# A change to a kernel

A Trainium2 kernel in raw Bass. Each change is traced through the code before it is run; then its result is given, and at the end why.

## The inputs

From the reference program:

~~~python
kernel_name = 'mk_xattn_ffn_d1_seqx_r4_b780c4'
~~~

The reference program's inputs, by name, type and shape:

~~~text
x: float32 [1, 2048, 256]
ctx_1024: float32 [1, 1601, 256]
L0_xattn_Wq: float32 [256, 256]
L0_xattn_bq: float32 [256]
L0_xattn_Wk: float32 [256, 256]
L0_xattn_bk: float32 [256]
L0_xattn_Wv: float32 [256, 256]
L0_xattn_bv: float32 [256]
L0_xattn_Wo: float32 [256, 256]
L0_xattn_bo: float32 [256]
L0_ffn_w1: float32 [1024, 256]
L0_ffn_b1: float32 [1024]
L0_ffn_w2: float32 [256, 1024]
L0_ffn_b2: float32 [256]
~~~

## The kernel

This version passes the check below. Parts that the changes do not touch are left out, as marked.

~~~python
from contextlib import ExitStack
import numpy as np
import concourse.bass as bass
from concourse import mybir
F32 = mybir.dt.float32
BF16 = mybir.dt.bfloat16
ALU = mybir.AluOpType
ACT = mybir.ActivationFunctionType
AX = mybir.AxisListType
P = 128
D = 256
DC = D // P
T = 2048
S = 1601
F = 1024
FB = F // P
BANK = 512
TOPK = 32
ROUNDS = TOPK // 8
TILES = T // P
PAIRS = TILES // 2
SB = -(-S // P)
S_LAST = S - (SB - 1) * P
SC = -(-S // BANK)
CHUNKS = [(c * BANK, min(BANK, S - c * BANK)) for c in range(SC)]
QUADS = [(g, min(g + 4, SB)) for g in range(0, SB, 4)]
NT = len(QUADS)
DV = D + 1
SCALE = float(D) ** -0.5
EPS = 1e-5
LOWEST = -3.4028234e38
MAGIC = 12582912.0
PIECE = 50
PIECES = S // PIECE
CAND = 8 * PIECES
TURNS = 1 + 2 + NT + 4 + 1 + NT
RESULTS = 1 + 1 + 2 + 4
LOOP = (2, PAIRS - 2)
LAST_ROUND = PAIRS + 2
class Count:
    def __init__(self, per_round):
        self.per_round, self.before, self.loop = per_round, 0, None
    def next(self):
        n = self.before
        self.before += 1
        return n if self.loop is None else (self.loop - LOOP[0]) * self.per_round + n
    def enter(self, register):
        self.loop, self.entry = register, self.before
    def leave(self):
        assert self.before == self.entry + self.per_round
        self.loop = None
        self.before = self.entry + self.per_round * (LOOP[1] - LOOP[0])
def rounds(engine, do_round, counts=()):
    for r in range(LOOP[0]):
        do_round(r, r)
    with engine.Fori(LOOP[0], LOOP[1]) as r:
        for c in counts:
            c.enter(r)
        do_round(r, LOOP[0])
        for c in counts:
            c.leave()
    for r in range(LOOP[1], LAST_ROUND):
        do_round(r, r)
def build(nc, x, ctx, Wq, bq, Wk, bk, Wv, bv, Wo, bo, w1, b1, w2, b2, out):
# ... lines 65 to 67 left out
    with ExitStack() as stack:
        def sb(name, shape, dt=F32):
            return stack.enter_context(nc.sbuf_tensor(name, shape, dt))
        def sem(name):
            return stack.enter_context(nc.semaphore(name))
        score = [stack.enter_context(nc.psum_tensor(f"score{c}", [P, BANK], F32)) for c in range(SC)]
        turn = [stack.enter_context(nc.psum_tensor(f"turn{c}", [P, BANK], F32)) for c in range(2)]
        result = [stack.enter_context(nc.psum_tensor(f"result{c}", [P, BANK], F32)) for c in range(2)]
        prep = turn + result
        W4 = {n: sb(f"w_{n}", [P, DC, D]) for n in "qkvo"}
        WT = {n: sb(f"wt_{n}", [P, DC, D]) for n in "qko"}
# ... lines 79 to 88 left out
        b2_bc = sb("b2_bc", [P, D])
# ... lines 90 to 92 left out
        wmean = sb("wmean", [P, 2])
        winv = sb("winv", [P, 2])
        minus_half = sb("minus_half", [P, 2])
        minus_one = sb("minus_one", [P, 2])
# ... lines 97 to 124 left out
        x_res = sb("x_res", [P, 2, D])
        x2 = sb("x2", [P, 2, D])
        ln2_part = sb("ln2_part", [P, 2, 6])
        ln2_mv = sb("ln2_mv", [P, 2, 2])
        cen = sb("cen", [P, 2, D])
        cen_max = sb("cen_max", [P, 2])
        row1 = sb("row1", [P, 12, 2])
        y1 = sb("y1", [P, 2, D])
        y1T = sb("y1T", [P, DC, 2 * P], BF16)
        g = sb("g", [P, 2, F])
        g_sq = sb("g_sq", [P, F], BF16)
        g_ssq = sb("g_ssq", [P, 2])
        g_max = sb("g_max", [P, 2])
        row2 = sb("row2", [P, 8, 2])
        y2 = sb("y2", [P, 2, F])
        y2T = sb("y2T", [P, FB, 2 * P], BF16)
        x2b = sb("x2b", [P, 2, D])
        o_sb = sb("o_sb", [P, 2, D])
        wqk_in, wvo_in, ctx_in, wff_in, bias_in = (sem(n) for n in ("wqk_in", "wvo_in", "ctx_in", "wff_in", "bias_in"))
        x_in_done, stored = sem("x_in_done"), sem("stored")
        x_res_in = [sem("x_res_in_0"), sem("x_res_in_1")]
        bv_spread, doubt_cleared = sem("bv_spread"), sem("doubt_cleared")
        const_ready, ident_ready = sem("const_ready"), sem("ident_ready")
        prep_ready, prep_taken = sem("prep_ready"), sem("prep_taken")
        wsum_ready, ternary_ready, wscale_step = sem("wsum_ready"), sem("ternary_ready"), sem("wscale_step")
        ln1_step, ln1_row, xn_ready, q_ready = sem("ln1_step"), sem("ln1_row"), sem("xn_ready"), sem("q_ready")
        s_ready, s_copied, cand_ready, max_ready = sem("s_ready"), sem("s_copied"), sem("cand_ready"), sem("max_ready")
        topk_step, settle_step, general_step = sem("topk_step"), sem("settle_step"), sem("general_step")
        e_ready, masked, p_ready = sem("e_ready"), sem("masked"), sem("p_ready")
        turned, turn_taken, xn_turned = sem("turned"), sem("turn_taken"), sem("xn_turned")
        result_ready, result_taken = sem("result_ready"), sem("result_taken")
        x2_step, xb_ready, bo_ready = sem("x2_step"), sem("xb_ready"), sem("bo_ready")
        row1_step, y1_ready, x2b_ready = sem("row1_step"), sem("y1_ready"), sem("x2b_ready")
        g_ready, g_sq_ready, g_max_ready = sem("g_ready"), sem("g_sq_ready"), sem("g_max_ready")
        row2_step, y2_ready = sem("row2_step"), sem("y2_ready")
        JOB_WQK = 0
        JOB_CTX = JOB_WQK + 2
        NCTX = -(-SB // 2)
        JOB_K = JOB_CTX + NCTX
        JOB_MEAN = JOB_K + SC * DC
        JOB_Q0 = JOB_MEAN + 1
        JOB_WO = JOB_Q0 + 2
        JOB_WVO = JOB_WO + 1
        JOB_BVO = JOB_WVO + 1
        JOB_VO = JOB_BVO + 1
        JOB_W1 = JOB_VO + NCTX
        JOB_W2 = JOB_W1 + 4
        PREPS = JOB_W2 + 4
        PREPS_BVO = JOB_BVO + 1 - 2
        ROW1, ROW2, X2S = 13, 8, 5
        def taken_h(j, u):
            last = isinstance(j, int) and j == PAIRS - 1
            return j * RESULTS + (4 if last else 5) + 2 * u
        def taken_out(j, u):
            last = isinstance(j, int) and j == PAIRS - 1
            return j * RESULTS + (7 if last else 9) + u
        waits_passed = {"pool": sem("pool_waits_passed"), "dve": sem("dve_waits_passed")}
        def wait_apart(engine, semaphore, value):
            engine.wait_ge(semaphore, value)
            if not isinstance(value, int):
                engine.sem_inc(waits_passed["pool" if engine.engine == nc.gpsimd.engine else "dve"], 1)
        block = stack.enter_context(nc.Block())
        @block.sync
        def _(sp):
            def w_load(n, W, s):
                sp.dma_start(W4[n][:, :, :], W.rearrange("(c p) d -> p c d", p=P)).then_inc(s, 16)
# ... lines 191 to 207 left out
            def load_x(j):
                for u in range(2):
                    sp.wait_ge(xn_ready, j * 2 + u - 1)
                    sp.dma_start(x_in[:, u, :], x_rows[bass.ds((j * 2 + u) * P, P), :]).then_inc(x_in_done, 16)
            def load_residual(t, u):
                sp.wait_ge(x2_step, (t - 2) * X2S + 2)
                sp.dma_start(x_res[:, u, :], x_rows[bass.ds(t * P, P), :]).then_inc(x_res_in[u], 16)
            load_x(1)
            def do_round(r, stage):
                if stage + 2 < PAIRS:
                    load_x(r + 2)
                if 1 <= stage < PAIRS:
                    load_residual(r * 2 + 1, 1)
                if stage >= 2:
                    for u in range(2):
                        sp.wait_ge(result_taken, taken_out(r - 2, u))
                        sp.dma_start(out_rows[bass.ds(((r - 2) * 2 + u) * P, P), :], o_sb[:, u, :]).then_inc(stored, 16)
                if stage + 1 < PAIRS:
                    load_residual(r * 2 + 2, 0)
# ... lines 227 to 229 left out
        def _(pool):
            pool.memset(ident[:, :], 0.0).then_inc(ident_ready, 1)
            pool.wait_ge(ident_ready, 1)
            pool.affine_select(out=ident[:, :], in_=ident[:, :], compare_op=ALU.not_equal, fill=1.0,
                               base=0, pattern=[[-1, P]], channel_multiplier=1).then_inc(ident_ready, 1)
            pool.memset(minus_half[:, :], -0.5).then_inc(const_ready, 1)
            pool.memset(minus_one[:, :], -1.0).then_inc(const_ready, 1)
            pool.memset(magic_col[:, :], MAGIC).then_inc(const_ready, 1)
            pool.memset(unmagic_col[:, :], -MAGIC).then_inc(const_ready, 1)
            pool.memset(ones[:, :], 1.0).then_inc(const_ready, 1)
            pool.memset(vo[:, :, D:DV], 1.0).then_inc(const_ready, 1)
# ... lines 241 to 244 left out
            pool.dma_start(b1_bc[:, :], b1.partition_broadcast(P)).then_inc(bias_in, 16)
            pool.dma_start(b2_bc[:, :], b2.partition_broadcast(P)).then_inc(bias_in, 16)
            pool.wait_ge(const_ready, 6)
            def normalise(j):
                wait_apart(pool, ln1_step, (j + 1) * 4)
                pool.tensor_scalar(ln1_r[:, 0, :], ln1_mv[:, :, 1], EPS, None, ALU.add).then_inc(ln1_row, 1)
                pool.wait_ge(ln1_row, j * 2 + 1)
                pool.tensor_tensor(ln1_r[:, 1, :], ln1_r[:, 0, :], minus_half[:, :], ALU.pow).then_inc(ln1_row, 1)
                wait_apart(pool, ln1_row, j * 2 + 2)
                for u in range(2):
                    pool.tensor_scalar(xn[:, u, :], x_in[:, u, :], ln1_mv[:, u, 0:1], ln1_r[:, 1, u:u + 1],
                                       ALU.subtract, ALU.mult).then_inc(xn_ready, 1)
            def residual(t, u):
                pool.wait_ge(x_res_in[u], (t // 2 + 1) * 16 if isinstance(t, int) else t * 8 + (16 - 8 * u))
                pool.tensor_tensor(x_res[:, u, :], x_res[:, u, :], bo_bc[:, :], ALU.add).then_inc(xb_ready, 1)
            def row_scales_1(j):
                mean_var, base = ln2_mv, j * ROW1
                wait_apart(pool, x2_step, (j + 1) * 2 * X2S)
                n = [0]
                def step(ins):
                    ins.then_inc(row1_step, 1)
                    n[0] += 1
                    wait_apart(pool, row1_step, base + n[0])
                ve, r1, r1s, vn, vne, r2, rr, z, zc, iz, sc, dq = (row1[:, k, :] for k in range(12))
                var = mean_var[:, :, 1]
                step(pool.tensor_scalar(ve, var, EPS, None, ALU.add))
                step(pool.tensor_tensor(r1, ve, minus_half[:, :], ALU.pow))
                step(pool.tensor_tensor(r1s, r1, r1, ALU.mult))
                step(pool.tensor_tensor(vn, r1s, var, ALU.mult))
                step(pool.tensor_scalar(vne, vn, EPS, None, ALU.add))
                step(pool.tensor_tensor(r2, vne, minus_half[:, :], ALU.pow))
                step(pool.tensor_tensor(rr, r1, r2, ALU.mult))
                step(pool.tensor_tensor(z, rr, cen_max[:, :], ALU.mult))
                step(pool.tensor_scalar(zc, z, 1e-5, None, ALU.max))
                step(pool.tensor_tensor(iz, zc, minus_one[:, :], ALU.pow))
                step(pool.tensor_scalar(iz, iz, 127.0, None, ALU.mult))
                step(pool.tensor_tensor(sc, iz, rr, ALU.mult))
                step(pool.tensor_scalar(dq, zc, 1.0 / 127.0, wmean[:, 0:1], ALU.mult, ALU.mult))
            def quantise_1(j):
                for u in range(2):
                    pool.tensor_scalar(y1[:, u, :], cen[:, u, :], row1[:, 10, u:u + 1], MAGIC,
                                       ALU.mult, ALU.add).then_inc(y1_ready, 1)
            def keep_residual(j):
                for u in range(2):
                    pool.tensor_tensor(x2b[:, u, :], x2[:, u, :], b2_bc[:, :], ALU.add).then_inc(x2b_ready, 1)
            def row_scales_2(j):
                base = j * ROW2
                pool.wait_ge(g_sq_ready, (j + 1) * 2)
                wait_apart(pool, g_max_ready, (j + 1) * 2)
                n = [0]
                def step(ins):
                    ins.then_inc(row2_step, 1)
                    n[0] += 1
                    wait_apart(pool, row2_step, base + n[0])
                ms, r, z, zc, iz, iz2, sc, dq = (row2[:, k, :] for k in range(8))
                step(pool.tensor_scalar(ms, g_ssq[:, :], 1.0 / F, EPS, ALU.mult, ALU.add))
                step(pool.tensor_tensor(r, ms, minus_half[:, :], ALU.pow))
                step(pool.tensor_tensor(z, r, g_max[:, :], ALU.mult))
                step(pool.tensor_scalar(zc, z, 1e-5, None, ALU.max))
                step(pool.tensor_tensor(iz, zc, minus_one[:, :], ALU.pow))
                step(pool.tensor_scalar(iz2, iz, 127.0, None, ALU.mult))
                step(pool.tensor_tensor(sc, iz2, r, ALU.mult))
                step(pool.tensor_scalar(dq, zc, 1.0 / 127.0, wmean[:, 1:2], ALU.mult, ALU.mult))
            normalise(0)
            pool.wait_ge(prep_ready, JOB_Q0 + 1)
            normalise(1)
            pool.wait_ge(wscale_step, 2)
            pool.wait_ge(bias_in, 6 * 16)
            pool.wait_ge(prep_taken, PREPS_BVO)
            pool.tensor_tensor(bo_bc[:, :], bo_bc[:, :], bvo_bc[:, :], ALU.add).then_inc(bo_ready, 1)
            pool.wait_ge(bo_ready, 1)
            residual(0, 0)
            def do_round(r, stage):
                if stage + 2 < PAIRS:
                    pool.wait_ge(xn_turned, r + 1)
                    normalise(r + 2)
                if 2 <= stage:
                    row_scales_2(r - 2)
                if 1 <= stage <= PAIRS:
                    row_scales_1(r - 1)
                    quantise_1(r - 1)
                if stage < PAIRS:
                    residual(r * 2 + 1, 1)
                if 1 <= stage <= PAIRS:
                    if stage >= 2:
                        pool.wait_ge(result_taken, taken_out(r - 2, 1))
                    keep_residual(r - 1)
                if stage + 1 < PAIRS:
                    residual(r * 2 + 2, 0)
            rounds(pool, do_round)
        @block.scalar
        def _(act):
            def taken(n, dst, src, **how):
                act.wait_ge(prep_ready, n + 1)
                act.activation(dst, src, ACT.Identity, **how).then_inc(prep_taken, 1)
            def bank(n):
                return prep[n % 4]
            def copy_scores(t, u, c):
                at, n = CHUNKS[c]
                act.wait_ge(s_ready, t * SC + c + 1)
                act.activation(s_sb[:, u, at:at + n], score[c][:, 0:n], ACT.Copy).then_inc(s_copied, 1)
            act.wait_ge(const_ready, 6)
            for k, n in enumerate("kq"):
                taken(JOB_WQK + k, WT[n][:, :, :], bank(JOB_WQK + k)[:, :].rearrange("p (c o) -> p c o", c=DC))
            for k in range(NCTX):
                n = min(2 * P, S - 2 * k * P)
                src = bank(JOB_CTX + k)[:, :].rearrange("p (c s) -> p c s", c=DC)[:, :, 0:n]
                taken(JOB_CTX + k, ctxT[:, :, 2 * k * P:2 * k * P + n], src)
            act.wait_ge(bias_in, 6 * 16)
            for k in range(SC * DC):
                (at, n), o = CHUNKS[k // DC], k % DC
                taken(JOB_K + k, kT[:, o, at:at + n], bank(JOB_K + k)[:, 0:n], bias=bk_col[:, o:o + 1])
            taken(JOB_Q0, xnT[:, :, :], bank(JOB_Q0)[:, :].rearrange("p (c t) -> p c t", c=DC))
            act.wait_ge(prep_ready, JOB_Q0 + 2)
            for o in range(DC):
                act.activation(qT[:, o, :], bank(JOB_Q0 + 1)[:, o * 2 * P:(o + 1) * 2 * P], ACT.Identity,
# ... lines 361 to 380 left out
            turns = Count(TURNS)
            def take_turn(dst, cols, parts=1, bias=None):
                k = turns.before % 2
                act.wait_ge(turned, turns.next() + 1)
                src = turn[k][0:dst.shape[0], 0:cols]
                if parts > 1:
                    src = src.rearrange("p (b n) -> p b n", b=parts)
                if bias is None:
                    act.activation(dst, src, ACT.Copy).then_inc(turn_taken, 1)
                else:
                    act.activation(dst, src, ACT.Identity, bias=bias).then_inc(turn_taken, 1)
            def take_weights(q):
                lo, hi = QUADS[q]
                rows = P if hi < SB else S_LAST
                take_turn(pT[0:rows, lo * P:hi * P], (hi - lo) * P)
            def exp_all(t, u):
                act.wait_ge(max_ready, t + 1)
                act.activation(e_all[:, u, :], s_sb[:, u, :], ACT.Exp, bias=neg_max[:, u:u + 1],
                               scale=SCALE).then_inc(e_ready, 1)
            def do_round(r, stage):
                if 1 <= stage < PAIRS:
                    act.wait_ge(p_ready, r * 2)
                    for c in range(SC):
                        copy_scores(r * 2 + 1, 1, c)
                if stage < PAIRS:
                    exp_all(r * 2, 0)
                if 1 <= stage <= PAIRS:
                    take_weights(0)
                    take_weights(1)
                if stage + 1 < PAIRS:
                    take_turn(xnT[:, :, :], 2 * D, DC)
                if 1 <= stage <= PAIRS:
                    take_weights(2)
                if stage + 1 < PAIRS:
                    for o in range(DC):
                        take_turn(qT[:, o, :], 2 * P, 1, bq_col[:, o:o + 1])
                if 1 <= stage <= PAIRS:
                    take_weights(3)
                if stage >= 2:
                    for u in range(2):
                        act.wait_ge(result_taken, taken_h(r - 2, u))
                        act.activation(g[:, u, :], g[:, u, :], ACT.Gelu).then_inc(g_ready, 1)
                    for u in range(2):
                        act.wait_ge(g_ready, (r - 2) * 2 + u + 1)
                        if u or stage >= 3:
                            act.wait_ge(g_sq_ready, (r - 2) * 2 + u)
                        act.activation(g_sq[:, :], g[:, u, :], ACT.Square,
                                       accum_out=g_ssq[:, u:u + 1]).then_inc(g_sq_ready, 1)
                if stage + 1 < PAIRS:
                    act.wait_ge(p_ready, r * 2 + 1)
                    for c in range(SC):
                        copy_scores(r * 2 + 2, 0, c)
                if stage < PAIRS:
                    exp_all(r * 2 + 1, 1)
                    for q in range(NT):
                        take_weights(q)
                if stage >= 2:
                    act.wait_ge(row2_step, (r - 1) * ROW2)
                    for u in range(2):
                        act.activation(y2[:, u, :], g[:, u, :], ACT.Identity, scale=row2[:, 6, u:u + 1],
                                       bias=magic_col[:, 0:1]).then_inc(y2_ready, 1)
                    for u in range(2):
                        for h in range(2):
                            take_turn(y2T[:, h * 4:h * 4 + 4, u * P:(u + 1) * P], BANK, 4, unmagic_col[:, 0:1])
                if 1 <= stage <= PAIRS:
                    take_turn(y1T[:, :, :], 2 * D, DC, unmagic_col[:, 0:1])
            rounds(act, do_round, [turns])
        @block.vector
        def _(dve):
            def ln1_part_stats(j):
                dve.wait_ge(x_in_done, (j + 1) * 32)
                for u in range(2):
                    dve.bn_stats(ln1_part[:, u, :], x_in[:, u, :]).then_inc(ln1_step, 1)
            def ln1_stats(j):
                for u in range(2):
                    wait_apart(dve, ln1_step, j * 4 + u + 1)
                    dve.bn_aggr(ln1_mv[:, u, :], ln1_part[:, u, :]).then_inc(ln1_step, 1)
            def candidates(t, u):
                wait_apart(dve, s_copied, (t + 1) * SC)
                for k in range(PIECES):
                    end = (k + 1) * PIECE if k < PIECES - 1 else S
                    ins = dve.max(cand[:, u, 8 * k:8 * k + 8], s_sb[:, u, k * PIECE:end])
                ins.then_inc(cand_ready, 1)
            TOPK_STEPS = 2 * ROUNDS - 1
            def best_8(t, u, k):
                if k == 0:
                    wait_apart(dve, cand_ready, t + 1)
                else:
                    wait_apart(dve, topk_step, t * TOPK_STEPS + 2 * k)
                dve.max(best[:, k, :], cand_left[:, :] if k else cand[:, u, :]).then_inc(topk_step, 1)
                if k == 0:
                    dve.wait_ge(topk_step, t * TOPK_STEPS + 1)
                    dve.tensor_scalar(neg_max[:, u:u + 1], best[:, 0, 0:1], -SCALE, None,
                                      ALU.mult).then_inc(max_ready, 1)
            def drop_8(t, u, k):
                wait_apart(dve, topk_step, t * TOPK_STEPS + 2 * k + 1)
                dve.match_replace(cand_left[:, :], best[:, k, :], cand_left[:, :] if k else cand[:, u, :],
                                  LOWEST).then_inc(topk_step, 1)
            SETTLE_STEPS = 8
            def settled(t, n):
                dve.wait_ge(settle_step, t * SETTLE_STEPS + n)
            def count_kept(t, u):
                least = best[:, ROUNDS - 1, 7:8]
                dve.wait_ge(topk_step, (t + 1) * TOPK_STEPS)
                dve.tensor_scalar(cand_ge[:, :], cand[:, u, :], least, 0.0, ALU.is_ge, ALU.add,
                                  accum_out=counts[:, 0:1]).then_inc(settle_step, 1)
                dve.wait_ge(settle_step, t * SETTLE_STEPS + 1)
                dve.tensor_scalar(cand_ge[:, 0:PIECES], cand[:, u, 7:CAND:8], least, 0.0, ALU.is_ge, ALU.add,
                                  accum_out=counts[:, 1:2]).then_inc(settle_step, 1)
            def doubts(t):
                settled(t, 2)
                dve.scalar_tensor_tensor(doubt[:, 0:1], counts[:, 0:1], float(TOPK), counts[:, 1:2], ALU.subtract,
                                         ALU.add).then_inc(settle_step, 1)
            def doubts_in_row(t):
                settled(t, 3)
                dve.transpose(doubt_row[:, 0:32], doubt[:, :]).then_inc(settle_step, 1)
            def gather_doubts(t):
                settled(t, 4)
                for k in range(1, 4):
                    dve.tensor_copy(doubt_row[0:1, 32 * k:32 * k + 32],
                                    doubt_row[32 * k:32 * k + 1, 0:32]).then_inc(settle_step, 1)
            def largest_doubt(t, u):
                settled(t, 7)
                dve.tensor_reduce(doubtful[:, u:u + 1], doubt_row[0:1, :], AX.X, ALU.max).then_inc(settle_step, 1)
            def weigh(t, u):
                dve.wait_ge(e_ready, t + 1)
                dve.scalar_tensor_tensor(e_all[:, u, :], s_sb[:, u, :], best[:, ROUNDS - 1, 7:8], e_all[:, u, :],
                                         ALU.is_ge, ALU.mult).then_inc(masked, 1)
                wait_apart(dve, settle_step, (t + 1) * SETTLE_STEPS)
                left = dve.value_load(doubtful[0:1, u:u + 1], min_val=0, max_val=2 * CAND)
                with dve.If(left > 0):
                    dve.sem_clear(general_step)
                    for k in range(ROUNDS):
                        src = s_left[:, :] if k else s_sb[:, u, :]
                        if k:
                            dve.wait_ge(general_step, 2 * k)
                        dve.max(best_of_all[:, :], src).then_inc(general_step, 1)
                        dve.wait_ge(general_step, 2 * k + 1)
                        dve.match_replace(s_left[:, :], best_of_all[:, :], src, LOWEST).then_inc(general_step, 1)
                    dve.wait_ge(general_step, 2 * ROUNDS)
                    dve.wait_ge(masked, t + 1)
                    dve.scalar_tensor_tensor(e_all[:, u, :], s_left[:, :], LOWEST, e_all[:, u, :], ALU.is_equal,
                                             ALU.mult).then_inc(general_step, 1)
                    dve.wait_ge(general_step, 2 * ROUNDS + 1)
                with dve.Else():
                    pass
                dve.wait_ge(masked, t + 1)
                dve.sem_inc(p_ready, 1)
            results = Count(RESULTS)
            def take_result():
                k, n = results.before % 2, results.next() + 1
                dve.wait_ge(result_ready, n)
                return result[k], n
            def attended(t, u, n):
                base = t * X2S
                if n == 0:
                    x2_bank[0], x2_bank[1] = take_result()
                    dve.wait_ge(xb_ready, t + 1)
                    dve.reciprocal(inv_sum[:, u:u + 1], x2_bank[0][:, D:DV]).then_inc(x2_step, 1)
                if n == 1:
                    if not isinstance(t, int) or t >= 2:
                        dve.wait_ge(x2b_ready, t - u)
                    dve.wait_ge(x2_step, base + 1)
                    dve.scalar_tensor_tensor(x2[:, u, :], x2_bank[0][:, 0:D], inv_sum[:, u:u + 1], x_res[:, u, :],
                                             ALU.mult, ALU.add).then_inc(result_taken, 1)
                if n == 2:
                    dve.wait_ge(result_taken, x2_bank[1])
                    dve.bn_stats(ln2_part[:, u, :], x2[:, u, :]).then_inc(x2_step, 1)
                if n == 3:
                    wait_apart(dve, x2_step, base + 2)
                    dve.bn_aggr(ln2_mv[:, u, :], ln2_part[:, u, :]).then_inc(x2_step, 1)
                if n == 4:
                    dve.wait_ge(x2_step, base + 3)
                    dve.tensor_scalar(cen[:, u, :], x2[:, u, :], ln2_mv[:, u, 0:1], None,
                                      ALU.subtract).then_inc(x2_step, 1)
                if n == 5:
                    dve.wait_ge(x2_step, base + 4)
                    dve.tensor_reduce(cen_max[:, u:u + 1], cen[:, u, :], AX.X, ALU.max,
                                      apply_absolute_value=True).then_inc(x2_step, 1)
            x2_bank = [None, None]
            def hidden(j):
                dve.wait_ge(row1_step, (j + 1) * ROW1)
                for u in range(2):
                    for h in range(2):
                        bank, _ = take_result()
                        dve.scalar_tensor_tensor(g[:, u, h * BANK:(h + 1) * BANK], bank[:, :], row1[:, 11, u:u + 1],
                                                 b1_bc[:, h * BANK:(h + 1) * BANK], ALU.mult,
                                                 ALU.add).then_inc(result_taken, 1)
            def gelu_max(j, u):
                dve.wait_ge(g_ready, j * 2 + u + 1)
                dve.tensor_reduce(g_max[:, u:u + 1], g[:, u, :], AX.X, ALU.max,
                                  apply_absolute_value=True).then_inc(g_max_ready, 1)
            def output(j, u):
                dve.wait_ge(x2b_ready, (j + 1) * 2)
                if not isinstance(j, int) or j > 0:
                    dve.wait_ge(stored, j * 32)
                bank, _ = take_result()
                dve.scalar_tensor_tensor(o_sb[:, u, :], bank[:, 0:D], row2[:, 7, u:u + 1],
                                         x2b[:, u, :], ALU.mult, ALU.add).then_inc(result_taken, 1)
            dve.memset(doubt[:, :], 0.0).then_inc(doubt_cleared, 1)
            dve.wait_ge(doubt_cleared, 1)
            for j in range(2):
                ln1_part_stats(j)
                ln1_stats(j)
            dve.wait_ge(const_ready, 6)
            dve.wait_ge(bias_in, 6 * 16)
            for c in range(DC):
                dve.tensor_scalar(bv_bc[:, c, :], ones[:, :], bv_col[:, c:c + 1], None, ALU.mult).then_inc(bv_spread, 1)
            dve.wait_ge(wff_in, 32)
            for k, w in enumerate((w1_sb, w2_sb)):
# ... lines 591 to 593 left out
            dve.tensor_scalar(wmean[:, :], prep[JOB_MEAN % 4][:, 0:2], 1.0 / (D * F), 1e-5,
                              ALU.mult, ALU.max).then_inc(wscale_step, 1)
            dve.wait_ge(wscale_step, 1)
            dve.reciprocal(winv[:, :], wmean[:, :]).then_inc(wscale_step, 1)
            dve.wait_ge(wscale_step, 2)
            for k, w in enumerate((w1_sb, w2_sb)):
                dve.tensor_scalar(w[:, :, :], w[:, :, :], winv[:, k:k + 1], MAGIC, ALU.mult,
                                  ALU.add).then_inc(wscale_step, 1)
                dve.wait_ge(wscale_step, 3 + k)
                dve.tensor_scalar(w[:, :, :], w[:, :, :], MAGIC + 1.0, MAGIC - 1.0, ALU.min,
                                  ALU.max).then_inc(ternary_ready, 1)
            candidates(0, 0)
            def do_round(r, stage):
# ... lines 607 to 653 left out
                if attention:
                    drop_8(r * 2 + 1, 1, 2)
                if attention:
                    best_8(r * 2 + 1, 1, 3)
                    count_kept(r * 2 + 1, 1)
                    doubts(r * 2 + 1)
                    doubts_in_row(r * 2 + 1)
                    gather_doubts(r * 2 + 1)
                    largest_doubt(r * 2 + 1, 1)
                    weigh(r * 2 + 1, 1)
                if stage + 1 < PAIRS:
                    candidates(r * 2 + 2, 0)
                if late:
                    output(r - 2, 0)
                    output(r - 2, 1)
                if attention:
                    for n in range(6):
                        attended(r * 2, 0, n)
                if x2_now:
                    hidden(r - 1)
            rounds(dve, do_round, [results])
        @block.tensor
        def _(pe):
            def prep_bank(n):
                if n >= 4:
                    pe.wait_ge(prep_taken, taken_before(n - 3))
                if n - 4 == JOB_MEAN:
                    pe.wait_ge(wscale_step, 1)
                return prep[n % 4]
            def taken_before(n):
                return n - (n > JOB_Q0 + 1) - (n > JOB_MEAN)
            def prep_turn(n, blocks):
                bank = prep_bank(n)
                for k, (src, at) in enumerate(blocks):
                    rows = src.shape[0]
                    ins = pe.transpose(bank[:, at:at + rows], src, ident[0:rows, 0:rows])
                ins.then_inc(prep_ready, 1)
            def weights_T(n, name):
                prep_turn(n, [(W4[name][:, o, c * P:(c + 1) * P], c * D + o * P) for c in range(DC) for o in range(DC)])
            def project(n0, w):
                for k in range(SC * DC):
                    (at, n), o = CHUNKS[k // DC], k % DC
                    bank = prep_bank(n0 + k)
                    for c in range(DC):
                        ins = pe.matmul(bank[:, 0:n], WT[w][:, c, o * P:(o + 1) * P], ctxT[:, c, at:at + n],
                                        start=(c == 0), stop=(c == DC - 1))
                    ins.then_inc(prep_ready, 1)
            def scores(t, u, c):
                at, n = CHUNKS[c]
                if u or not isinstance(t, int) or t > 0:
                    pe.wait_ge(s_copied, (t - 1) * SC + c + 1)
                for k in range(DC):
                    ins = pe.matmul(score[c][:, 0:n], qT[:, k, u * P:(u + 1) * P], kT[:, k, at:at + n],
                                    start=(k == 0), stop=(k == DC - 1))
                ins.then_inc(s_ready, 1)
# ... lines 709 to 773 left out
            def turn_bank():
                k, first = turns.before % 2, turns.loop is None and turns.before < 2
                n = turns.next()
                if not first:
                    pe.wait_ge(turn_taken, n - 1)
                return turn[k]
            def result_bank():
                k, first = results.before % 2, results.loop is None and results.before < 2
                n = results.next()
                if not first:
                    pe.wait_ge(result_taken, n - 1)
                return result[k]
            def turn_weights(u, q):
                bank = turn_bank()
                lo, hi = QUADS[q]
                for b in range(lo, hi):
                    n = P if b < SB - 1 else S_LAST
                    ins = pe.transpose(bank[0:n, (b - lo) * P:(b - lo + 1) * P],
                                       e_all[:, u, b * P:b * P + n], ident[:, :])
                ins.then_inc(turned, 1)
            def weighted(bank, q, landed):
                pe.wait_ge(turn_taken, landed)
                lo, hi = QUADS[q]
                for b in range(lo, hi):
                    n = P if b < SB - 1 else S_LAST
                    ins = pe.matmul(bank[:, 0:DV], pT[0:n, b * P:(b + 1) * P], vo[0:n, b, :],
                                    start=(b == 0), stop=(b == SB - 1))
                return ins
            def turn_y2(u, h):
                bank = turn_bank()
                for k in range(4):
                    ins = pe.transpose(bank[:, k * P:(k + 1) * P], y2[:, u, (h * 4 + k) * P:(h * 4 + k + 1) * P],
                                       ident[:, :])
                ins.then_inc(turned, 1)
            def turn_pair(src):
                bank = turn_bank()
                for c in range(DC):
                    for u in range(2):
                        ins = pe.transpose(bank[:, c * D + u * P:c * D + (u + 1) * P], src[:, u, c * P:(c + 1) * P],
                                           ident[:, :])
                ins.then_inc(turned, 1)
            def turned_so_far():
                n = turns.before
                return n if turns.loop is None else (turns.loop - LOOP[0]) * TURNS + n
            def sum_weighted(landed):
                bank = result_bank()
                for q in range(NT):
                    ins = weighted(bank, q, landed[q])
                ins.then_inc(result_ready, 1)
            def do_round(r, stage):
# ... lines 824 to 852 left out
                if more:
                    pe.wait_ge(turn_taken, queries_landed)
                    for c in range(SC):
                        scores(r * 2 + 2, 0, c)
                if stage < PAIRS:
                    pe.wait_ge(p_ready, r * 2 + 1)
                    for q in range(NT):
                        turn_weights(0, q)
                        landed[q] = turned_so_far()
                        if more and q % 2:
                            scores(r * 2 + 3, 1, q // 2)
                if late:
                    for u in range(2):
                        pe.wait_ge(y2_ready, (r - 2) * 2 + u + 1)
                        for h in range(2):
                            turn_y2(u, h)
                    for u in range(2):
                        bank = result_bank()
                        pe.wait_ge(turn_taken, turned_so_far() - 2 + 2 * u)
                        for b in range(FB):
                            ins = pe.matmul(bank[:, 0:D], y2T[:, b, u * P:(u + 1) * P], w2T[:, b, :],
                                            start=(b == 0), stop=(b == FB - 1))
                        ins.then_inc(result_ready, 1)
                if stage < PAIRS:
                    sum_weighted(landed)
                if more:
                    for c in range(NT // 2, SC):
                        scores(r * 2 + 3, 1, c)
                if before:
                    pe.wait_ge(y1_ready, r * 2)
                    turn_pair(y1)
                    y1_landed = turned_so_far()
                    for u in range(2):
                        for h in range(2):
# ... lines 887 to 894 left out
_INS = ["x", "ctx_1024", "L0_xattn_Wq", "L0_xattn_bq", "L0_xattn_Wk", "L0_xattn_bk", "L0_xattn_Wv", "L0_xattn_bv",
        "L0_xattn_Wo", "L0_xattn_bo", "L0_ffn_w1", "L0_ffn_b1", "L0_ffn_w2", "L0_ffn_b2"]
def kernel(**inputs):
# ... lines 898 to 901 left out
    for name in _INS:
        a = np.ascontiguousarray(inputs[name])
        arrays[f"in_{name}"] = a
        args.append(nc.dram_tensor(f"in_{name}", a.shape, mybir.dt.from_np(a.dtype), kind="ExternalInput").ap())
    args.append(nc.dram_tensor("out", (1, T, D), F32, kind="ExternalOutput").ap())
# ... lines 907 to 910 left out
~~~

## The check

Each version is built for the chip and then run in the instruction-level simulator with its race detector on. The run must end, and the outputs must be finite and agree with the reference within bounds. A version can fail by a data race, a semaphore race, a deadlock, NaN or inf, wrong values, a read of memory that it has not written, or a refusal by the build. The simulator fills memory that was never written with NaN and refuses most reads of bytes that still belong to an earlier tile. The race detector takes semaphore waits and drains, with what follows from them, as order. Queue order serves between TensorE's matmuls and transposes, except in the row-tile case below; on another engine it does not order a compute instruction's write after an earlier compute instruction's read, whatever the distance. It also counts as data races, when nothing orders them, two engines on one PSUM bank and 32-partition quadrant, reads included; two matmuls from different row tiles of one tiling mode into one bank and quadrant; and two Pool instructions in which different Q7 cores both read or both write the same 16 partitions, the cores being counted from each operand's start partition. A wait on an engine's compute instruction covers its earlier compute instructions. Most reads of SBUF or PSUM bytes last written under another tensor's name are refused, padding included.

## Change 1, to the kernel above

~~~diff
--- before.py
+++ after.py
@@ -35,6 +35,7 @@
 CAND = 8 * PIECES
 TURNS = 1 + 2 + NT + 4 + 1 + NT
 RESULTS = 1 + 1 + 2 + 4
+ROW1, ROW2, X2S = 7, 7, 5
 LOOP = (2, PAIRS - 2)
 LAST_ROUND = PAIRS + 2
 class Count:
@@ -128,16 +129,17 @@
         ln2_mv = sb("ln2_mv", [P, 2, 2])
         cen = sb("cen", [P, 2, D])
         cen_max = sb("cen_max", [P, 2])
-        row1 = sb("row1", [P, 12, 2])
+        row1 = sb("row1", [P, ROW1, 2])
         y1 = sb("y1", [P, 2, D])
         y1T = sb("y1T", [P, DC, 2 * P], BF16)
         g = sb("g", [P, 2, F])
         g_sq = sb("g_sq", [P, F], BF16)
         g_ssq = sb("g_ssq", [P, 2])
         g_max = sb("g_max", [P, 2])
-        row2 = sb("row2", [P, 8, 2])
+        row2 = sb("row2", [P, ROW2, 2])
         y2 = sb("y2", [P, 2, F])
         y2T = sb("y2T", [P, FB, 2 * P], BF16)
+        x2_kept = sb("x2_kept", [P, 2, D])
         x2b = sb("x2b", [P, 2, D])
         o_sb = sb("o_sb", [P, 2, D])
         wqk_in, wvo_in, ctx_in, wff_in, bias_in = (sem(n) for n in ("wqk_in", "wvo_in", "ctx_in", "wff_in", "bias_in"))
@@ -155,6 +157,7 @@
         result_ready, result_taken = sem("result_ready"), sem("result_taken")
         x2_step, xb_ready, bo_ready = sem("x2_step"), sem("xb_ready"), sem("bo_ready")
         row1_step, y1_ready, x2b_ready = sem("row1_step"), sem("y1_ready"), sem("x2b_ready")
+        x2_kept_ready = sem("x2_kept_ready")
         g_ready, g_sq_ready, g_max_ready = sem("g_ready"), sem("g_sq_ready"), sem("g_max_ready")
         row2_step, y2_ready = sem("row2_step"), sem("y2_ready")
         JOB_WQK = 0
@@ -171,13 +174,12 @@
         JOB_W2 = JOB_W1 + 4
         PREPS = JOB_W2 + 4
         PREPS_BVO = JOB_BVO + 1 - 2
-        ROW1, ROW2, X2S = 13, 8, 5
         def taken_h(j, u):
             last = isinstance(j, int) and j == PAIRS - 1
             return j * RESULTS + (4 if last else 5) + 2 * u
         def taken_out(j, u):
-            last = isinstance(j, int) and j == PAIRS - 1
-            return j * RESULTS + (7 if last else 9) + u
+            left = PAIRS - 1 - j if isinstance(j, int) else PAIRS
+            return j * RESULTS + (7 if left == 0 else 9 if left == 1 else 10) + u
         waits_passed = {"pool": sem("pool_waits_passed"), "dve": sem("dve_waits_passed")}
         def wait_apart(engine, semaphore, value):
             engine.wait_ge(semaphore, value)
@@ -265,28 +267,28 @@
                     ins.then_inc(row1_step, 1)
                     n[0] += 1
                     wait_apart(pool, row1_step, base + n[0])
-                ve, r1, r1s, vn, vne, r2, rr, z, zc, iz, sc, dq = (row1[:, k, :] for k in range(12))
-                var = mean_var[:, :, 1]
-                step(pool.tensor_scalar(ve, var, EPS, None, ALU.add))
-                step(pool.tensor_tensor(r1, ve, minus_half[:, :], ALU.pow))
-                step(pool.tensor_tensor(r1s, r1, r1, ALU.mult))
-                step(pool.tensor_tensor(vn, r1s, var, ALU.mult))
-                step(pool.tensor_scalar(vne, vn, EPS, None, ALU.add))
-                step(pool.tensor_tensor(r2, vne, minus_half[:, :], ALU.pow))
-                step(pool.tensor_tensor(rr, r1, r2, ALU.mult))
-                step(pool.tensor_tensor(z, rr, cen_max[:, :], ALU.mult))
-                step(pool.tensor_scalar(zc, z, 1e-5, None, ALU.max))
-                step(pool.tensor_tensor(iz, zc, minus_one[:, :], ALU.pow))
-                step(pool.tensor_scalar(iz, iz, 127.0, None, ALU.mult))
-                step(pool.tensor_tensor(sc, iz, rr, ALU.mult))
-                step(pool.tensor_scalar(dq, zc, 1.0 / 127.0, wmean[:, 0:1], ALU.mult, ALU.mult))
+                shifted, r, z, step_size, inverse, sc, dq = (row1[:, k, :] for k in range(7))
+                step(pool.tensor_scalar(shifted, mean_var[:, :, 1], 1.0 + EPS, EPS * EPS, ALU.mult, ALU.add))
+                step(pool.tensor_tensor(r, shifted, minus_half[:, :], ALU.pow))
+                step(pool.tensor_tensor(z, r, cen_max[:, :], ALU.mult))
+                step(pool.tensor_scalar(step_size, z, 1e-5, 1.0 / 127.0, ALU.max, ALU.mult))
+                step(pool.tensor_tensor(inverse, step_size, minus_one[:, :], ALU.pow))
+                step(pool.tensor_tensor(sc, inverse, r, ALU.mult))
+                step(pool.tensor_scalar(dq, step_size, wmean[:, 0:1], None, ALU.mult))
             def quantise_1(j):
                 for u in range(2):
-                    pool.tensor_scalar(y1[:, u, :], cen[:, u, :], row1[:, 10, u:u + 1], MAGIC,
+                    pool.tensor_scalar(y1[:, u, :], cen[:, u, :], row1[:, 5, u:u + 1], MAGIC,
                                        ALU.mult, ALU.add).then_inc(y1_ready, 1)
             def keep_residual(j):
+                if not isinstance(j, int) or j > 0:
+                    pool.wait_ge(x2b_ready, j * 2)
                 for u in range(2):
-                    pool.tensor_tensor(x2b[:, u, :], x2[:, u, :], b2_bc[:, :], ALU.add).then_inc(x2b_ready, 1)
+                    pool.tensor_tensor(x2_kept[:, u, :], x2[:, u, :], b2_bc[:, :], ALU.add).then_inc(x2_kept_ready, 1)
+            def move_residual(j):
+                if not isinstance(j, int) or j > 0:
+                    pool.wait_ge(result_taken, taken_out(j - 1, 1))
+                wait_apart(pool, x2_kept_ready, (j + 1) * 2)
+                pool.tensor_copy(x2b[:, :, :], x2_kept[:, :, :]).then_inc(x2b_ready, 2)
             def row_scales_2(j):
                 base = j * ROW2
                 pool.wait_ge(g_sq_ready, (j + 1) * 2)
@@ -296,15 +298,14 @@
                     ins.then_inc(row2_step, 1)
                     n[0] += 1
                     wait_apart(pool, row2_step, base + n[0])
-                ms, r, z, zc, iz, iz2, sc, dq = (row2[:, k, :] for k in range(8))
-                step(pool.tensor_scalar(ms, g_ssq[:, :], 1.0 / F, EPS, ALU.mult, ALU.add))
-                step(pool.tensor_tensor(r, ms, minus_half[:, :], ALU.pow))
+                mean_sq, r, z, step_size, inverse, sc, dq = (row2[:, k, :] for k in range(7))
+                step(pool.tensor_scalar(mean_sq, g_ssq[:, :], 1.0 / F, EPS, ALU.mult, ALU.add))
+                step(pool.tensor_tensor(r, mean_sq, minus_half[:, :], ALU.pow))
                 step(pool.tensor_tensor(z, r, g_max[:, :], ALU.mult))
-                step(pool.tensor_scalar(zc, z, 1e-5, None, ALU.max))
-                step(pool.tensor_tensor(iz, zc, minus_one[:, :], ALU.pow))
-                step(pool.tensor_scalar(iz2, iz, 127.0, None, ALU.mult))
-                step(pool.tensor_tensor(sc, iz2, r, ALU.mult))
-                step(pool.tensor_scalar(dq, zc, 1.0 / 127.0, wmean[:, 1:2], ALU.mult, ALU.mult))
+                step(pool.tensor_scalar(step_size, z, 1e-5, 1.0 / 127.0, ALU.max, ALU.mult))
+                step(pool.tensor_tensor(inverse, step_size, minus_one[:, :], ALU.pow))
+                step(pool.tensor_tensor(sc, inverse, r, ALU.mult))
+                step(pool.tensor_scalar(dq, step_size, wmean[:, 1:2], None, ALU.mult))
             normalise(0)
             pool.wait_ge(prep_ready, JOB_Q0 + 1)
             normalise(1)
@@ -319,6 +320,7 @@
                     pool.wait_ge(xn_turned, r + 1)
                     normalise(r + 2)
                 if 2 <= stage:
+                    move_residual(r - 2)
                     row_scales_2(r - 2)
                 if 1 <= stage <= PAIRS:
                     row_scales_1(r - 1)
@@ -326,8 +328,6 @@
                 if stage < PAIRS:
                     residual(r * 2 + 1, 1)
                 if 1 <= stage <= PAIRS:
-                    if stage >= 2:
-                        pool.wait_ge(result_taken, taken_out(r - 2, 1))
                     keep_residual(r - 1)
                 if stage + 1 < PAIRS:
                     residual(r * 2 + 2, 0)
@@ -402,8 +402,6 @@
                     act.wait_ge(p_ready, r * 2)
                     for c in range(SC):
                         copy_scores(r * 2 + 1, 1, c)
-                if stage < PAIRS:
-                    exp_all(r * 2, 0)
                 if 1 <= stage <= PAIRS:
                     take_weights(0)
                     take_weights(1)
@@ -411,6 +409,8 @@
                     take_turn(xnT[:, :, :], 2 * D, DC)
                 if 1 <= stage <= PAIRS:
                     take_weights(2)
+                if stage < PAIRS:
+                    exp_all(r * 2, 0)
                 if stage + 1 < PAIRS:
                     for o in range(DC):
                         take_turn(qT[:, o, :], 2 * P, 1, bq_col[:, o:o + 1])
@@ -437,7 +437,7 @@
                 if stage >= 2:
                     act.wait_ge(row2_step, (r - 1) * ROW2)
                     for u in range(2):
-                        act.activation(y2[:, u, :], g[:, u, :], ACT.Identity, scale=row2[:, 6, u:u + 1],
+                        act.activation(y2[:, u, :], g[:, u, :], ACT.Identity, scale=row2[:, 5, u:u + 1],
                                        bias=magic_col[:, 0:1]).then_inc(y2_ready, 1)
                     for u in range(2):
                         for h in range(2):
@@ -455,12 +455,14 @@
                 for u in range(2):
                     wait_apart(dve, ln1_step, j * 4 + u + 1)
                     dve.bn_aggr(ln1_mv[:, u, :], ln1_part[:, u, :]).then_inc(ln1_step, 1)
-            def candidates(t, u):
-                wait_apart(dve, s_copied, (t + 1) * SC)
-                for k in range(PIECES):
+            def candidates(t, u, part=0, parts=1):
+                if part == 0:
+                    wait_apart(dve, s_copied, (t + 1) * SC)
+                for k in range(part * PIECES // parts, (part + 1) * PIECES // parts):
                     end = (k + 1) * PIECE if k < PIECES - 1 else S
                     ins = dve.max(cand[:, u, 8 * k:8 * k + 8], s_sb[:, u, k * PIECE:end])
-                ins.then_inc(cand_ready, 1)
+                if part == parts - 1:
+                    ins.then_inc(cand_ready, 1)
             TOPK_STEPS = 2 * ROUNDS - 1
             def best_8(t, u, k):
                 if k == 0:
@@ -539,7 +541,7 @@
                     dve.reciprocal(inv_sum[:, u:u + 1], x2_bank[0][:, D:DV]).then_inc(x2_step, 1)
                 if n == 1:
                     if not isinstance(t, int) or t >= 2:
-                        dve.wait_ge(x2b_ready, t - u)
+                        dve.wait_ge(x2_kept_ready, t - u)
                     dve.wait_ge(x2_step, base + 1)
                     dve.scalar_tensor_tensor(x2[:, u, :], x2_bank[0][:, 0:D], inv_sum[:, u:u + 1], x_res[:, u, :],
                                              ALU.mult, ALU.add).then_inc(result_taken, 1)
@@ -558,12 +560,13 @@
                     dve.tensor_reduce(cen_max[:, u:u + 1], cen[:, u, :], AX.X, ALU.max,
                                       apply_absolute_value=True).then_inc(x2_step, 1)
             x2_bank = [None, None]
+            X2_PARTS = 6
             def hidden(j):
                 dve.wait_ge(row1_step, (j + 1) * ROW1)
                 for u in range(2):
                     for h in range(2):
                         bank, _ = take_result()
-                        dve.scalar_tensor_tensor(g[:, u, h * BANK:(h + 1) * BANK], bank[:, :], row1[:, 11, u:u + 1],
+                        dve.scalar_tensor_tensor(g[:, u, h * BANK:(h + 1) * BANK], bank[:, :], row1[:, 6, u:u + 1],
                                                  b1_bc[:, h * BANK:(h + 1) * BANK], ALU.mult,
                                                  ALU.add).then_inc(result_taken, 1)
             def gelu_max(j, u):
@@ -575,7 +578,7 @@
                 if not isinstance(j, int) or j > 0:
                     dve.wait_ge(stored, j * 32)
                 bank, _ = take_result()
-                dve.scalar_tensor_tensor(o_sb[:, u, :], bank[:, 0:D], row2[:, 7, u:u + 1],
+                dve.scalar_tensor_tensor(o_sb[:, u, :], bank[:, 0:D], row2[:, 6, u:u + 1],
                                          x2b[:, u, :], ALU.mult, ALU.add).then_inc(result_taken, 1)
             dve.memset(doubt[:, :], 0.0).then_inc(doubt_cleared, 1)
             dve.wait_ge(doubt_cleared, 1)
@@ -661,14 +664,14 @@
                     gather_doubts(r * 2 + 1)
                     largest_doubt(r * 2 + 1, 1)
                     weigh(r * 2 + 1, 1)
-                if stage + 1 < PAIRS:
-                    candidates(r * 2 + 2, 0)
+                for n in range(X2_PARTS):
+                    if stage + 1 < PAIRS:
+                        candidates(r * 2 + 2, 0, n, X2_PARTS)
+                    if attention:
+                        attended(r * 2, 0, n)
                 if late:
                     output(r - 2, 0)
                     output(r - 2, 1)
-                if attention:
-                    for n in range(6):
-                        attended(r * 2, 0, n)
                 if x2_now:
                     hidden(r - 1)
             rounds(dve, do_round, [results])
@@ -859,8 +862,9 @@
                     for q in range(NT):
                         turn_weights(0, q)
                         landed[q] = turned_so_far()
-                        if more and q % 2:
-                            scores(r * 2 + 3, 1, q // 2)
+                        if more:
+                            scores(r * 2 + 3, 1, q)
+                    sum_weighted(landed)
                 if late:
                     for u in range(2):
                         pe.wait_ge(y2_ready, (r - 2) * 2 + u + 1)
@@ -873,11 +877,6 @@
                             ins = pe.matmul(bank[:, 0:D], y2T[:, b, u * P:(u + 1) * P], w2T[:, b, :],
                                             start=(b == 0), stop=(b == FB - 1))
                         ins.then_inc(result_ready, 1)
-                if stage < PAIRS:
-                    sum_weighted(landed)
-                if more:
-                    for c in range(NT // 2, SC):
-                        scores(r * 2 + 3, 1, c)
                 if before:
                     pe.wait_ge(y1_ready, r * 2)
                     turn_pair(y1)
~~~

### Trace

1. The hunks in order.
- `ROW1, ROW2, X2S = 7, 7, 5` at module level; row1 and row2 shrink to 7 columns.
- New buffer x2_kept [P, 2, D], new semaphore x2_kept_ready.
- `taken_out` gives 7, 9 or 10 by distance from the last pair.
- row_scales_1 and row_scales_2 become 7 steps; sc moves to column 5, dq to 6.
- keep_residual writes x2_kept; move_residual copies it to x2b; the old Pool wait on `taken_out(r - 2, 1)` goes.
- ACT: `exp_all(r * 2, 0)` moves behind take_weights(2); y2 reads column 5.
- DVE: candidates in parts, interleaved with `attended(r * 2, 0, n)`, both before output; attended waits on x2_kept_ready.
- PE: one scores chunk after each turn_weights; sum_weighted before the y2 work.

2. Constants: PAIRS 8, SC 4, NT 4, RESULTS 8, PIECES 32. Round 0 gives one result, round 1 gives 1+1+4, so 7 stand before round 2. Each full round adds 8, so 8r-9 stand before round r. The beginning of do_round is left out on PE and DVE; the old constants fix one result there, tile 2r-1.

3. Does the new taken_out count correctly? Pair j goes out in round j+2, before which 8j+7 are taken. Then come tile 2r-1, tile 2r, and the outputs: 8j+10+u. For j=6, round 8 has no tile 16: 55+1+1+u = 57+u = 48+9+u. For j=7, round 9 starts at 55+7=62, so 63+u = 56+7+u. All three branches agree. taken_h counts what precedes hidden, whose total is unchanged, and hidden's own results up to u: 8j+5+2u, and 60+2u for j=7. The PE order (sum, outputs, hidden) equals the DVE order (attended, output, hidden), and bank parity comes from the same Count, so each engine names the same bank. result_bank waits for `n - 1` taken results, which frees the bank.

4. Arithmetic of the scales. Old rr² was 1/((var+e)·(var/(var+e)+e)) = 1/(var(1+e)+e²). The new shifted is `1.0 + EPS, EPS * EPS` with mult, add: the same. step_size is max(z,1e-5)/127, its inverse 127/zc, sc inverse·r, dq step_size·wmean. Only last-bit rounding differs. Seven steps match ROW1 and ROW2 on both chains; readers use 5 (quantise_1, y2) and 6 (hidden, output). Each step is followed by a wait on its own count, which closes read-after-write on Pool.

5. Does anything still protect row2 column 6? output(j) reads it on DVE in round j+2; row_scales_2(j+1) rewrites it in round j+3. The removed wait used to guard this. Now `move_residual(r - 2)` stands in front of row_scales_2 and waits for `taken_out(j - 1, 1)`, exactly the output of the preceding pair. Column 5 is read by ACT before the matmul that output consumed. For row1, row_scales_1(j+1) waits x2_step (j+2)·10, counted by DVE after hidden(j), which itself followed quantise_1(j) through y1_ready, PE and result_ready. Both rows are protected.

6. The residual buffers.
- x2_kept: keep_residual(j) overwrites what move_residual(j-1) read. It waits `x2b_ready, j * 2`; moves 0..j-1 have added exactly 2j.
- Loop entry r=2: move_residual(0) has a register j, so it waits result_taken at -8+11=3, already reached from round 1, and x2_kept_ready 2 from keep_residual(0).
- Middle, r=5: j=3, waits 16+11=27; output(2,1) in round 4 is result 23+2+2=27.
- r=8: j=6, waits 40+11=51; round 7 starts at 47, +4 = 51. keep_residual(7) waits 14, reached by moves 0..6.
- r=9: j=7 waits 48+10=58; round 8 gives 55+1+2=58. x2_kept_ready is 16, and output(7) waits x2b_ready 16.
x2b is rewritten only after both outputs read it, and read only after the move.

7. `then_inc(x2b_ready, 2)` on a Pool instruction: the Trainium skill's overview says compute semaphores increment by 1. Every wait on x2b_ready is even, so the count is right for a step of 2. Whether a builder refuses it is not shown; this remains a small risk. tensor_copy on Pool touches only SBUF, and each core stays on its own 16 partitions.

8. x2, cen, ln2 buffers. attended n==1 waits `x2_kept_ready, t - u`: 2r for tile 2r, that is keep_residual(0..r-1). That Pool instruction follows row_scales_1 and quantise_1, so reads of ln2_mv, cen and cen_max are covered before n=2..5 overwrite them. n==0 writes only inv_sum, whose earlier reader was waited for through result_taken.

9. Can attended(2r) waiting on Pool before output make a cycle? Pool round r needs output(r-3) (DVE round r-1), g_sq and g_max of r-2, and x2_step 10r. The gelu_max call is in left-out lines; no printed line after them calls it, and the old output needed it too, so it lies earlier in the round. PE sum_weighted needs ACT take_weights, which follow `exp_all(r * 2 + 1, 1)` on max_ready 2r+2, already given. No edge returns to the waiting DVE.

10. PE scores per q: scores(2r+3,1,q) waits s_copied (2r+2)·4+q+1. ACT performs those copies after p_ready 2r+1 and before it takes any of tile 2r's weight turns; they need only s_ready of tile 2r+2, issued earlier on PE. q runs 0..3, covering all SC=4 chunks once. The y2 turns stay contiguous, so `turned_so_far() - 2 + 2 * u` still names the right turns. ACT's turn order is unchanged, and no turn moved on PE.

11. exp_all(2r,0) later: does something in take_weights(0..2) or xnT need e_ready of tile 2r? They need p_ready 2r and normalise(r+1), both from round r-1. An exp placed later only releases earlier turns. Its write of e_all[:,0] follows the turned waits of tile 2r-2, and weigh still waits e_ready. DVE rewrites neg_max[:,0] only after that wait.

12. candidates in 6 parts: 0-5, 5-10, 10-16, 16-21, 21-26, 26-32. All 32 pieces occur, the last with end=S. The s_copied wait is at part 0, the increment at part 5, and a wait on it covers the earlier ones. The default call has part 0 equal to parts-1. cand[:,0]'s old readers were completed by settle and topk waits. In round 7 only attended runs; in round 8 neither runs.

13. hidden(r-1) writes g over what ACT read for y2(r-2); it still follows output(r-2), whose result depends on y2. SP stores use the recomputed taken_out, and load_residual(2r+2,0) needs x2_step 10r+2, given before output. The buffers' own sizes grow by 2048-48 bytes per partition; the total cannot be formed.

14. Forecast: no fault follows from the printed lines. The riskiest new access is the x2b overwrite by move_residual, closed by `pool.wait_ge(result_taken, taken_out(j - 1, 1))`. What remains is the increment of 2 and the left-out parts of do_round. A pass is expected.

Verdict before the run: it passes the check (chance of passing: 85 in 100).

### Result

The version passed the check.

## Why change 1 passed

A near version deadlocked:

~~~text
DeadlockException: Deadlock detected!
simulate(): machine quiescent with 8 timeline(s) still parked — deadlock:
  Core 0: DVE waits for PL, PL waits for DVE.
  The program has branches, so an instruction said to be still to come may never run.
  Core 0: DVE is stuck at I-3701 (FusedRegOps, just before kernel.py:538): x2b_ready (Sem142) is 2 and must be >= 4. PL I-415 (TensorTensor, kernel.py:282) would add 1, but PL is stuck at it; 7 more instructions would add to it.
[cut]
~~~

From that version to this one (the hunks that bear on the fault; 2 others are left out):

~~~diff
--- before.py
+++ after.py
@@ -279,6 +281,13 @@
                                        ALU.mult, ALU.add).then_inc(y1_ready, 1)
             def keep_residual(j):
+                if not isinstance(j, int) or j > 0:
+                    pool.wait_ge(x2b_ready, j * 2)
                 for u in range(2):
-                    pool.tensor_tensor(x2b[:, u, :], x2[:, u, :], b2_bc[:, :], ALU.add).then_inc(x2b_ready, 1)
+                    pool.tensor_tensor(x2_kept[:, u, :], x2[:, u, :], b2_bc[:, :], ALU.add).then_inc(x2_kept_ready, 1)
+            def move_residual(j):
+                if not isinstance(j, int) or j > 0:
+                    pool.wait_ge(result_taken, taken_out(j - 1, 1))
+                wait_apart(pool, x2_kept_ready, (j + 1) * 2)
+                pool.tensor_copy(x2b[:, :, :], x2_kept[:, :, :]).then_inc(x2b_ready, 2)
             def row_scales_2(j):
                 base = j * ROW2
@@ -312,4 +321,5 @@
                     normalise(r + 2)
                 if 2 <= stage:
+                    move_residual(r - 2)
                     row_scales_2(r - 2)
                 if 1 <= stage <= PAIRS:
@@ -319,6 +329,4 @@
                     residual(r * 2 + 1, 1)
                 if 1 <= stage <= PAIRS:
-                    if stage >= 2:
-                        pool.wait_ge(result_taken, taken_out(r - 2, 1))
                     keep_residual(r - 1)
                 if stage + 1 < PAIRS:
@@ -534,5 +542,5 @@
                 if n == 1:
                     if not isinstance(t, int) or t >= 2:
-                        dve.wait_ge(x2b_ready, t - u)
+                        dve.wait_ge(x2_kept_ready, t - u)
                     dve.wait_ge(x2_step, base + 1)
                     dve.scalar_tensor_tensor(x2[:, u, :], x2_bank[0][:, 0:D], inv_sum[:, u:u + 1], x_res[:, u, :],
~~~

The change puts `attended(r * 2, 0, n)` ahead of `output(r - 2, …)` on DVE. In the near version, `attended` at n == 1 waited on `x2b_ready, t - u`. Only `keep_residual(r - 1)` brings that count to 2r, and it stood behind `pool.wait_ge(result_taken, taken_out(r - 2, 1))`, which the later output must satisfy.

At r = 2, tile 4 needs `x2b_ready` 4. Seven results precede the round and tile 3 makes 8; tile 4 and the two outputs would make 9, 10 and 11. Pool needs 11. The message fits: DVE sees 2 and needs 4, and PL is stuck at I-415. The message does not name the semaphore of I-415, but kernel.py:282 is the `tensor_tensor` of `keep_residual`, and the only wait between it and the Pool instruction before it is the one on `result_taken`.

The passing version splits the buffer. `attended` waits on `x2_kept_ready`, which `keep_residual` raises without needing the current outputs. `move_residual(r - 2)` waits for `taken_out(r - 3, 1)`, met in DVE round r - 1, and still guards x2b against overwriting before output reads it.

The kernel before the change had the same waits (with 10 in place of 11 at that round) but issued both outputs before `attended`, so no cycle arose. The deciding rule comes from the code and the message: an engine cannot wait for a count that needs a later instruction in its own stream.

The trace in hindsight. The forecast was right. Step 9 decided it: of the outputs, Pool round r needs only output(r-3), from DVE round r-1, up to `keep_residual(r - 1)`. Steps 3 and 6 supply the counts, and 11, 27, 51 and 58 for `taken_out` recount correctly. Step 9 placed gelu_max in left-out lines by inference, and step 2 inferred one result there; the pass is consistent with both. The result settles step 7's doubt for the build and simulator: `then_inc(x2b_ready, 2)` was accepted. The Trainium skill's overview states increments of 1 for compute semaphores, and the chip was not run. Whether the buffers of step 13 fit is settled too, as the build accepted them; the total itself is still not shown.

To carry over. When a consumer is moved ahead of another on one engine, follow each semaphore it waits on through the other engine's preceding waits, and check that none needs the work now placed later. A buffer whose release depends on that later work can be split so that the early reader's release is counted separately.
